# A change to a kernel

A Trainium2 kernel in Tile for eight cores. Each change is traced through the code before it is run; then its result is given, and at the end why.

## The inputs

From the reference program:

~~~python
kernel_name = 'mk_flamingo_gated_d1_seqx_r4_a3a7af'
~~~

The reference program's inputs, by name, type and shape, before any split over the cores:

~~~text
x: bfloat16 [16, 256, 256]
ctx_1024: bfloat16 [16, 256, 256]
g_xattn: bfloat16 [1]
g_ffn: bfloat16 [1]
L0_xattn_wq: bfloat16 [256, 256]
L0_xattn_wk: bfloat16 [256, 256]
L0_xattn_wv: bfloat16 [256, 256]
L0_ffn_Wg: bfloat16 [8, 256]
L0_ffn_W1: bfloat16 [8, 704, 256]
L0_ffn_W2: bfloat16 [8, 704, 256]
L0_ffn_W3: bfloat16 [8, 256, 704]
~~~

## The kernel

This version passes the check below.

~~~python
import concourse.bass as bass
from concourse import mybir
from concourse.dve_ops import TENSOR_MUL_SAT, TENSOR_SCALAR_MUL_SAT
from concourse.libnrt import ArmIdentity, fabric_of
F32 = mybir.dt.float32
BF = mybir.dt.bfloat16
FH = mybir.dt.float16
I32 = mybir.dt.int32
U32 = mybir.dt.uint32
AF = mybir.ActivationFunctionType
ALU = mybir.AluOpType
AX = mybir.AxisListType
ET = mybir.EngineType
GROUPS = [list(range(8))]
BIG = 3.0e38
def input_shard_spec():
    ax = ("core_a", "core_b", "hbm")
    return {
        "x": (ax, None, None),
        "ctx_1024": (ax, None, None),
        "L0_ffn_W1": (ax, None, None),
        "L0_ffn_W2": (ax, None, None),
        "L0_ffn_W3": (ax, None, None),
    }
def chip_arms():
    arms = {}
    for k in range(128):
        a = ArmIdentity(k, n=128)
        arms[a.logical] = a
    return arms
def kernel(tc, ins, outs):
    nc = tc.nc
    x_d, c_d = ins["x"], ins["ctx_1024"]
    w1_d, w2_d, w3_d = ins["L0_ffn_W1"], ins["L0_ffn_W2"], ins["L0_ffn_W3"]
    out_d = outs[0]
    V, A, G, T, SP = nc.vector, nc.scalar, nc.gpsimd, nc.tensor, nc.sync
    arms, fab = chip_arms(), fabric_of(None)
    def root_of(arm):
        t = arms[arm.logical - arm.logical % 8].pa
        return t, fab.reachable_engines(arm.pa.rid, arm.pa.se_id, t.rid, t.se_id)
    with tc.sbuf_pool(name="sb", bufs=1) as sb, tc.psum_pool(name="ps", bufs=1) as pp:
        def tl(name, shape, dt, **kw):
            return sb.tile(shape, dt, name=name, **kw)
        bank = [pp.tile([128, 512], F32, name=f"bank{i}") for i in range(8)]
        def bv(i, dt=F32):
            return bank[i][:] if dt == F32 else bank[i][:].bitcast(dt)
        cyc = [0, 1, 2, 3, 4, 5]
        def nxt():
            i = cyc.pop(0)
            cyc.append(i)
            return i
        with tc.manual_schedule(engines={ET.PE, ET.Activation, ET.DVE, ET.Pool}):
            wc = tl("wc", [128, 11, 256], BF, tag="r3")
            w3 = tl("w3", [128, 2, 704], BF, tag="r0")
            gx = tl("gx", [128, 2], BF)
            wg = tl("wg", [8, 256], BF)
            def warm(n, i=None):
                for _ in range(n):
                    T.matmul(bv(7)[:, 64:512] if i is None else bv(i), lhsT=zz[:, 0:128], rhs=zz[:, 0:448 if i is None else 512], start=True, stop=True)
            wqk = tl("wqk", [128, 3, 2, 256], BF, tag="r2")
            xb = tl("xb", [128, 2, 2, 256], BF)
            cb = tl("cb", [128, 2, 2, 256], BF)
            for i, nm in ((0, "L0_xattn_wq"), (1, "L0_xattn_wk")):
                (SP, A)[i].dma_start(out=wqk[:, i, :, :], in_=ins[nm][:, :].rearrange("(t p) h -> p t h", p=128))
            SP.dma_start(out=cb[:].rearrange("p b j d -> p b (j d)"), in_=c_d[:, :, :].rearrange("b (p j) d -> p b (j d)", j=2))
            A.dma_start(out=xb[:].rearrange("p b j d -> p b (j d)"), in_=x_d[:, :, :].rearrange("b (p j) d -> p b (j d)", j=2))
            SP.dma_start(out=wc[:, 1:6, :], in_=w1_d[0, 0:640, :].rearrange("(p j) d -> p j d", j=5))
            A.dma_start(out=wqk[:, 2, :, :], in_=ins["L0_xattn_wv"][:, :].rearrange("(t p) h -> p t h", p=128))
            SP.dma_start(out=wc[:, 6:11, :], in_=w2_d[0, 0:640, :].rearrange("(p j) d -> p j d", j=5))
            SP.dma_start(out=w3[:], in_=w3_d[0, :, :].rearrange("(t p) h -> p t h", p=128))
            cs, xs = [cb[:, b] for b in range(2)], [xb[:, b] for b in range(2)]
            idb = tl("idb", [128, 128], BF)
            idh = tl("idh", [128, 128], FH)
            ones = tl("ones", [128, 128], BF)
            tri = tl("tri", [128, 128], BF)
            io256 = tl("io256", [128, 256], BF)
            io512 = tl("io512", [128, 512], FH)
            io8 = tl("io8", [128, 8], F32)
            iof = tl("iof", [128, 512], F32, tag="q1")
            zz = tl("zz", [128, 512], BF)
            mh = tl("mh", [128, 4], F32)
            z8 = tl("z8", [128, 8], F32)
            ci = tl("ci", [128, 4], I32)
            wT = tl("wT", [128, 22, 128], BF)
            w3T = tl("w3T", [128, 6, 2, 128], BF)
            WT1 = tl("WT1", [128, 8, 1536], BF)
            WT2 = tl("WT2", [128, 8, 1280], BF)
            W3 = tl("W3", [128, 8, 1536], BF)
            ev = tl("ev", [128, 8, 2, 2, 256], BF)
            V.memset(zz[:], 0.0)
            V.memset(mh[:], -0.5)
            V.memset(z8[:], 0.0)
            for i, v in enumerate((1, 2, 256, 768)):
                V.memset(ci[:, i:i + 1], v)
            dum = tl("dum", [128, 2], F32)
            A.activation(out=dum[:], in_=mh[:, 0:2], func=AF.Tanh)
            G.memset(ones[:], 1.0)
            G.affine_select(out=idb[:], in_=ones[:], compare_op=ALU.is_equal, fill=0.0, base=0,
                            pattern=[[1, 128]], channel_multiplier=-1)
            G.dma_start(out=wg[:], in_=ins["L0_ffn_Wg"][:, :])
            G.dma_start(out=wc[0:64, 0, :], in_=w1_d[0, 640:704, :])
            G.dma_start(out=wc[64:128, 0, :], in_=w2_d[0, 640:704, :])
            G.memset(w3T[64:128, 5, :, :], 0.0)
            G.dma_start(out=gx[:, 0:1], in_=ins["g_xattn"][:].unsqueeze(0).broadcast_to([128, 1]))
            G.dma_start(out=gx[:, 1:2], in_=ins["g_ffn"][:].unsqueeze(0).broadcast_to([128, 1]))
            G.tensor_copy(out=idh[:], in_=idb[:])
            G.affine_select(out=tri[:], in_=ones[:], compare_op=ALU.is_ge, fill=0.0, base=0,
                            pattern=[[1, 128]], channel_multiplier=-1)
            for i in range(6):
                T.matmul(bv(i), lhsT=zz[:, 0:128], rhs=zz[:], start=True, stop=True)
            why = "a group has 256 tokens and 512 pairs"
            _, cr = nc.values_load_multi_w_load_instructions(
                ci[0:1, 0:4], engines=(ET.Activation, ET.DVE, ET.PE), min_val=1, max_val=768, skip_runtime_bounds_check_because=why)
            c1, c2, c256, c768 = cr
            gs = tl("gs", [8, 1], F32)
            wgc = tl("wgc", [8, 256], BF)
            wgf = tl("wgf", [8, 256], F32)
            wgh = tl("wgh", [8, 2, 256], BF)
            wgT = tl("wgT", [128, 2, 2, 8], BF)
            A.activation(out=wgc[:], in_=wg[:], func=AF.Identity, scale=-1.0 / 256, accum_out=gs[:])
            A.activation(out=wgh[:, 0, :], in_=wg[:], func=AF.Identity, bias=gs[:])
            th = tl("th", [128, 2], F32)
            G.tensor_scalar(out=wgf[:], in0=wg[:], scalar1=gs[:], scalar2=None, op0=ALU.add)
            G.tensor_tensor(out=wgh[:, 1, :], in0=wgf[:], in1=wgh[:, 0, :], op=ALU.subtract)
            wcoll = tc.collective(replica_groups=GROUPS, shared_outs=[WT1[:], WT2[:], W3[:]], sems=3, stream="w")
            wcc = wcoll.__enter__()
            def w_tr(blocks, p):
                for i, (t, j) in enumerate(blocks):
                    T.transpose(p[:, i * 128:(i + 1) * 128], wc[:, j, t * 128:(t + 1) * 128], idb[:])
            def w_out(eng, o0, n, p):
                eng(out=wT[:, o0:o0 + n, :].rearrange("p j q -> p (j q)"), in_=p[:, 0:n * 128])
            wqkT = tl("wqkT", [128, 3, 2, 256], BF, tag="r1")
            cx = [tl(f"cx{b}", [128, 2, 2, 2, 128], BF) for b in range(2)]
            def tr_qkv(i, p):
                for ht in range(2):
                    for dt in range(2):
                        T.transpose(p[:, ht * 256 + dt * 128: ht * 256 + dt * 128 + 128],
                                    wqk[:, i, dt, ht * 128:(ht + 1) * 128], idb[:])
            def tr_cx(b, p):
                for w, src in enumerate((cs[b], xs[b])):
                    for dt in range(2):
                        for j in range(2):
                            o = ((w * 2 + dt) * 2 + j) * 128
                            T.transpose(p[:, o:o + 128], src[:, j, dt * 128:(dt + 1) * 128], idb[:])
            def cx_out(b, w, p):
                A.copy(out=cx[b][:, w, :, :, :].rearrange("p t j q -> p (t j q)"), in_=p[:, w * 512:w * 512 + 512])
            for i in (1, 0):
                tr_qkv(i, bv(2, BF)[:, i * 512:(i + 1) * 512])
            V.tensor_copy(out=wqkT[:, 0:2, :, :].rearrange("p i a b -> p (i a b)"), in_=bv(2, BF))
            warm(1, 6)
            tr_cx(0, bv(3, BF))
            cx_out(0, 0, bv(3, BF))
            cx_out(0, 1, bv(3, BF))
            warm(1, 7)
            pm = [bv(m)[:, 0:256] for m in (1, 2)]
            for m in range(2):
                for k in range(2):
                    T.matmul(pm[m], lhsT=wqkT[:, 1, k, m * 128:(m + 1) * 128], rhs=wqkT[:, 0, k, :], start=k == 0, stop=k == 1)
            tr_cx(1, bv(4, BF))
            tr_qkv(2, bv(5, BF)[:, 0:512])
            for hl in range(2):
                for dt in range(2):
                    T.transpose(bv(3, BF)[:, (hl * 2 + dt) * 8:(hl * 2 + dt) * 8 + 8], wgh[:, hl, dt * 128:(dt + 1) * 128], idb[0:8, 0:8])
            for t in range(2):
                w_tr([(t, j) for j in range(1, 6)], bv(7 - t, BF))
            w_tr([(0, 0), (1, 0)], bv(5, BF)[:, 512:768])
            st = tl("st", [128, 4, 6], F32)
            mv = tl("mv", [128, 4, 2], F32)
            rs = tl("rs", [128, 4], F32)
            ms = tl("ms", [128, 2], F32)
            Mh = tl("Mh", [128, 2, 2, 256], BF, tag="q0")
            def x_stat(*qs):
                for q in qs:
                    V.bn_stats(out=st[:, q, :], in_=xs[q // 2][:, q % 2, :])
            def x_agg(b):
                for q in (b * 2, b * 2 + 1):
                    V.bn_aggr(out=mv[:, q, :], in_=st[:, q, :])
            def x_rs(b):
                r = rs[:, b * 2:b * 2 + 2]
                V.tensor_scalar(out=r, in0=mv[:, b * 2:b * 2 + 2, 1], scalar1=1e-5, scalar2=None, op0=ALU.add)
                G.tensor_tensor(out=r, in0=r, in1=mh[:, 0:2], op=ALU.pow)
            for m in range(2):
                V.tensor_reduce(out=ms[:, m:m + 1], in_=pm[m], axis=AX.X, op=ALU.add)
            V.tensor_scalar(out=ms[:], in0=ms[:], scalar1=-1.0 / 256, scalar2=None, op0=ALU.mult)
            for m in range(2):
                A.activation(out=Mh[:, 0, m, :], in_=pm[m], func=AF.Identity, bias=ms[:, m:m + 1])
            for m in range(2):
                V.scalar_tensor_tensor(out=Mh[:, 1, m, :], in0=pm[m], scalar=ms[:, m:m + 1],
                                       in1=Mh[:, 0, m, :], op0=ALU.add, op1=ALU.subtract)
            V.tensor_copy(out=wgT[:].rearrange("p a b c -> p (a b c)"), in_=bv(3, BF)[:, 0:32])
            cx_out(1, 0, bv(4, BF))
            A.copy(out=wqkT[:, 2, :, :].rearrange("p a b -> p (a b)"), in_=bv(5, BF)[:, 0:512])
            w_out(V.tensor_copy, 2, 5, bv(7, BF))
            w_out(V.tensor_copy, 7, 5, bv(6, BF))
            w_out(A.copy, 0, 2, bv(5, BF)[:, 512:768])
            winc1 = wcc.remote_dma_broadcast_einops(
                WT1[:], wT[:, 0:12, :].rearrange("p j q -> p (j q)"), remote_sem=wcc.sems[0], repeat="R p f -> S p R f")
            GW = [tl(f"GW{b}", [128, 2, 2, 256], BF) for b in range(2)]
            vv = [tl(f"vv{b}", [128, 2, 256], FH) for b in range(2)]
            Pt = [tl(f"P{b}", [128, 2, 256], FH) for b in range(2)]
            nb = [tl(f"nb{b}", [128, 2], F32) for b in range(2)]
            sm = [tl(f"sm{b}", [128, 2], F32) for b in range(2)]
            wu = tl("wu", [128, 2, 16], BF)
            vw = [tl(f"vw{b}", [128, 2, 2, 8], FH) for b in range(2)]
            pGv = [bv(i).rearrange("p (m d) -> p m d", m=2) for i in (0, 5)]
            pv = [bv(4 - b) for b in range(2)]
            plv = [[bv(1)[:, 0:256], bv(2)[:, 0:256]], [bv(0)[:, 0:256], bv(1)[:, 0:256]]]
            pu = bv(6)[:, 128:144]
            def gw_mm(b):
                for m in range(2):
                    n = 0
                    for hl in range(2):
                        for k in range(2):
                            T.matmul(pGv[b][:, m, :], lhsT=Mh[:, hl, k, m * 128:(m + 1) * 128],
                                     rhs=cx[b][:, 0, k, :, :].rearrange("p j q -> p (j q)"), start=n == 0, stop=n == 3)
                            n += 1
            def gw_hi(b):
                A.copy(out=GW[b][:, 0, :, :], in_=pGv[b])
            def gw_lo(b):
                V.tensor_tensor(out=GW[b][:, 1, :, :], in0=pGv[b], in1=GW[b][:, 0, :, :], op=ALU.subtract)
            def logits(b, hl):
                for j in range(2):
                    for k in range(2):
                        T.matmul(plv[b][j], lhsT=cx[b][:, 1, k, j, :], rhs=GW[b][:, hl, k, :], start=hl + k == 0, stop=hl + k == 2)
            def s_red(b, j):
                V.tensor_reduce(out=nb[b][:, j:j + 1], in_=plv[b][j], axis=AX.X, op=ALU.max)
            def s_exp(b, j):
                V.scalar_tensor_tensor(out=nb[b][:, j:j + 1], in0=nb[b][:, j:j + 1], scalar=-1.0,
                                       in1=rs[:, b * 2 + j:b * 2 + j + 1], op0=ALU.mult, op1=ALU.mult)
                A.activation(out=Pt[b][:, j, :], in_=plv[b][j], func=AF.Exp, bias=nb[b][:, j:j + 1],
                             scale=rs[:, b * 2 + j:b * 2 + j + 1], accum_out=sm[b][:, j:j + 1])
            def vw_evac(b):
                ps = bv(6 + b)
                V.tensor_copy(out=vw[b][:, 0, :, :].rearrange("p j e -> p (j e)"), in_=ps[:, 0:16])
                V.tensor_tensor(out=vw[b][:, 1, :, :].rearrange("p j e -> p (j e)"), in0=ps[:, 0:16],
                                in1=vw[b][:, 0, :, :].rearrange("p j e -> p (j e)"), op=ALU.subtract)
            def pv_mm(b):
                for j in range(2):
                    for k in range(2):
                        T.matmul(pv[b][:, j * 256:(j + 1) * 256], lhsT=cx[b][:, 0, k, j, :], rhs=wqk[:, 2, k, :], start=k == 0, stop=k == 1)
            def vv_out(b):
                A.copy(out=vv[b][:].rearrange("p j d -> p (j d)"), in_=pv[b])
            def vw_mm(b):
                ps = bv(6 + b)
                for j in range(2):
                    n = 0
                    for k in range(2):
                        for hl in range(2):
                            T.matmul(ps[:, j * 8:j * 8 + 8], lhsT=cx[b][:, 0, k, j, :], rhs=wu[:, hl, k * 8:k * 8 + 8], start=n == 0, stop=n == 3)
                            n += 1
            gw_mm(0)
            gw_hi(0)
            x_stat(0)
            gw_mm(1)
            gw_hi(1)
            gw_lo(0)
            logits(0, 0)
            logits(0, 1)
            x_stat(1)
            x_agg(0)
            x_rs(0)
            s_red(0, 0)
            s_red(0, 1)
            G.iota(iof[:], pattern=[[1, 512]], base=1, channel_multiplier=0,
                   allow_small_or_imprecise_dtypes=True)
            G.tensor_scalar(out=io8[:], in0=iof[:, 0:8], scalar1=-1.0, scalar2=None, op0=ALU.add)
            G.tensor_copy(out=io256[:], in_=iof[:, 0:256])
            G.tensor_copy(out=io512[:], in_=iof[:])
            cx_out(1, 1, bv(4, BF))
            A.activation(out=th[:], in_=gx[:], func=AF.Tanh)
            for m in range(2):
                n = 0
                for k in range(2):
                    for hl in range(2):
                        T.matmul(pu[:, m * 8:m * 8 + 8], lhsT=wqkT[:, 2, k, m * 128:(m + 1) * 128], rhs=wgT[:, hl, k, :],
                                 start=n == 0, stop=n == 3)
                        n += 1
            V.tensor_copy(out=wu[:, 0, :], in_=pu)
            V.tensor_tensor(out=wu[:, 1, :], in0=pu, in1=wu[:, 0, :], op=ALU.subtract)
            w_tr([(0, j) for j in range(6, 11)], bv(3, BF))
            w_out(A.copy, 12, 5, bv(3, BF))
            w_tr([(1, j) for j in range(6, 11)], bv(7, BF))
            s_exp(0, 0)
            s_exp(0, 1)
            w_out(A.copy, 17, 5, bv(7, BF))
            winc2 = wcc.remote_dma_broadcast_einops(
                WT2[:], wT[:, 12:22, :].rearrange("p j q -> p (j q)"), remote_sem=wcc.sems[1], repeat="R p f -> S p R f")
            gw_lo(1)
            pv_mm(0)
            vw_mm(0)
            logits(1, 0)
            logits(1, 1)
            w3p, w3q = bv(3, BF), bv(7, BF)[:, 512:1024]
            def w3_tr(js):
                for j in js:
                    for dt in range(2):
                        o = (j * 2 + dt) * 128
                        if j < 4:
                            T.transpose(w3p[:, o:o + 128], w3[:, dt, 0:640].rearrange("p (q j) -> p j q", j=5)[:, j, :], idb[:])
                        elif j == 4:
                            T.transpose(w3q[:, o - 1024:o - 896], w3[:, dt, 0:640].rearrange("p (q j) -> p j q", j=5)[:, j, :], idb[:])
                        else:
                            T.transpose(w3q[0:64, o - 1024:o - 896], w3[:, dt, 640:704], idb[:])
            def w3_out(a, n, eng):
                if a < 4:
                    eng(out=w3T[:, a:a + n, :, :].rearrange("p j t q -> p (j t q)"), in_=w3p[:, a * 256:(a + n) * 256])
                else:
                    eng(out=w3T[:, 4, :, :].rearrange("p t q -> p (t q)"), in_=w3q[:, 0:256])
                    eng(out=w3T[0:64, 5, :, :].rearrange("p t q -> p (t q)"), in_=w3q[0:64, 256:512])
            def w3_send():
                wi = wcc.remote_dma_broadcast_einops(
                    W3[:], w3T[:].rearrange("p j t q -> p (j t q)"), remote_sem=wcc.sems[2], repeat="R p f -> S p R f")
                wcc.wait_inc(wcc.sems[0], winc1, acquire=[WT1[:]])
                wcc.wait_inc(wcc.sems[1], winc2, acquire=[WT2[:]])
                wcc.wait_inc(wcc.sems[2], wi, acquire=[W3[:]])
                wcoll.__exit__(None, None, None)
            PT = [tl(f"PT{b}", [128, 2, 2, 128], FH) for b in range(2)]
            x1 = [tl(f"x1_{b}", [128, 2, 256], F32) for b in range(2)]
            xtb = [tl(f"xtb{b}", [128, 2, 256], BF) for b in range(2)]
            S = [tl(f"S{b}", [128, 2, 8, 256], BF) for b in range(2)]
            rank = [tl(f"rank{b}", [128, 24], F32) for b in range(2)]
            oh = [tl(f"oh{b}", [128, 2, 2, 8], BF) for b in range(2)]
            wts = [tl(f"wts{b}", [128, 2, 2], F32) for b in range(2)]
            po_ = [None, None]
            mx8 = [tl(f"mx8{b}", [128, 2, 8], F32) for b in range(2)]
            ix8 = [tl(f"ix8{b}", [128, 2, 8], U32) for b in range(2)]
            msk = [tl(f"msk{b}", [128, 2, 8], BF) for b in range(2)]
            posm = [tl(f"posm{b}", [128, 2, 8], F32) for b in range(2)]
            st2 = [tl(f"st2{b}", [128, 2, 6], F32) for b in range(2)]
            mv2 = [tl(f"mv2{b}", [128, 2, 2], F32) for b in range(2)]
            rs2 = [tl(f"rs2{b}", [128, 2], F32) for b in range(2)]
            nbm = [tl(f"nbm{b}", [128, 2], F32) for b in range(2)]
            nbi = [tl(f"nbi{b}", [128, 2, 8], I32) for b in range(2)]
            bas = [tl(f"bas{b}", [128, 8], F32) for b in range(2)]
            def st_scale(b, j):
                V.reciprocal(out=sm[b][:, j:j + 1], in_=sm[b][:, j:j + 1])
                V.tensor_scalar(out=Pt[b][:, j, :], in0=Pt[b][:, j, :], scalar1=sm[b][:, j:j + 1], scalar2=th[:, 0:1],
                                op0=ALU.mult, op1=ALU.mult)
            pPT = [[bv(2, FH)[:, 0:256], bv(5, FH)[:, 0:256]], [bv(2, FH)[:, 0:256], bv(2, FH)[:, 256:512]]]
            def st_tr(b, j):
                for kt in range(2):
                    T.transpose(pPT[b][j][:, kt * 128:kt * 128 + 128], Pt[b][:, j, kt * 128:(kt + 1) * 128], idh[:])
            def st_pt(b, j, eng):
                eng(out=PT[b][:, j, :, :].rearrange("p a c -> p (a c)"), in_=pPT[b][j])
            def st_pv(b):
                po = bv((4, 5)[b]).rearrange("p (j d) -> p j d", j=2)
                po_[b] = po
                ps = bv(6 + b)
                for j in range(2):
                    o = ps[:, 16 + j * 8:24 + j * 8]
                    n = 0
                    for k in range(2):
                        for hl in range(2):
                            T.matmul(o, lhsT=cx[b][:, 1, k, j, :], rhs=wgT[:, hl, k, :], start=n == 0, stop=False)
                            n += 1
                    for kt in range(2):
                        for hl in range(2):
                            n += 1
                            T.matmul(o, lhsT=PT[b][:, j, kt, :], rhs=vw[b][:, hl, kt, :], start=False, stop=n == 8)
            def st_pvo(b):
                po = po_[b]
                for j in range(2):
                    T.matmul(po[:, j, :], lhsT=idb[:], rhs=xs[b][:, j, :], start=True, stop=False)
                    for kt in range(2):
                        T.matmul(po[:, j, :], lhsT=PT[b][:, j, kt, :], rhs=vv[b][:, kt, :], start=False, stop=kt == 1)
            def st_top(b):
                ps = bv(6 + b)
                for j in range(2):
                    V.max(out=mx8[b][:, j, :], in_=ps[:, 16 + j * 8:24 + j * 8])
                for j in range(2):
                    V.max_index(out=ix8[b][:, j, :], in_max=mx8[b][:, j, :], in_values=ps[:, 16 + j * 8:24 + j * 8])
            def st_oh(b):
                V.tensor_tensor(out=oh[b][:], in0=io8[:].unsqueeze(1).unsqueeze(1).broadcast_to([128, 2, 2, 8]),
                                in1=ix8[b][:, :, 0:2].unsqueeze(3).broadcast_to([128, 2, 2, 8]), op=ALU.is_equal)
                V.tensor_tensor(out=msk[b][:], in0=oh[b][:, :, 0, :], in1=oh[b][:, :, 1, :], op=ALU.add)
            def st_rank(b):
                ps = bv(6 + b)
                T.matmul(ps[:, 32:40], lhsT=tri[:], rhs=msk[b][:, 0, :], start=True, stop=True)
                T.matmul(ps[:, 40:48], lhsT=tri[:], rhs=msk[b][:, 1, :], start=True, stop=False)
                T.matmul(ps[:, 40:48], lhsT=ones[:], rhs=msk[b][:, 0, :], start=False, stop=True)
                for j in range(2):
                    T.matmul(ps[:, 48:56], lhsT=ones[:], rhs=msk[b][:, j, :], start=j == 0, stop=j == 1)
            def st_stat(b):
                for j in range(2):
                    V.bn_stats(out=st2[b][:, j, :], in_=po_[b][:, j, :])
            def st_agg(b):
                for j in range(2):
                    V.bn_aggr(out=mv2[b][:, j, :], in_=st2[b][:, j, :])
                V.tensor_scalar(out=rs2[b][:], in0=mv2[b][:, :, 1], scalar1=1e-5, scalar2=None, op0=ALU.add)
                G.tensor_tensor(out=rs2[b][:], in0=rs2[b][:], in1=mh[:, 0:2], op=ALU.pow)
            def st_pos(b):
                ps = bv(6 + b)
                V.tensor_tensor(out=posm[b][:], in0=ps[:, 32:48].rearrange("p (j e) -> p j e", j=2), in1=msk[b][:], op=ALU.mult)
                V.tensor_scalar(out=nbi[b][:, 0, :], in0=ps[:, 48:56], scalar1=1.0, scalar2=None, op0=ALU.max)
            def st_rcopy(b):
                A.copy(out=rank[b][:], in_=bv(6 + b)[:, 32:56])
            def st_nbm(b):
                V.scalar_tensor_tensor(out=nbm[b][:], in0=mv2[b][:, :, 0], scalar=-1.0, in1=rs2[b][:], op0=ALU.mult, op1=ALU.mult)
            def st_xtb(b, js=(0, 1)):
                for j in js:
                    if b == 0 and j == 0:
                        V.tensor_scalar(out=xtb[b][:, j, :], in0=po_[b][:, j, :], scalar1=rs2[b][:, j:j + 1], scalar2=nbm[b][:, j:j + 1],
                                        op0=ALU.mult, op1=ALU.add)
                        continue
                    A.activation(out=xtb[b][:, j, :], in_=po_[b][:, j, :], func=AF.Identity, bias=nbm[b][:, j:j + 1], scale=rs2[b][:, j:j + 1])
            def st_x1(b):
                A.copy(out=x1[b][:], in_=po_[b])
            def st_bas(b):
                cnt = rank[b][:, 16:24]
                V.tensor_tensor_scan(out=bas[b][:], data0=cnt, data1=z8[:], initial=0.0, op0=ALU.add, op1=ALU.add)
                V.tensor_tensor(out=bas[b][:], in0=bas[b][:], in1=cnt, op=ALU.subtract)
                V.tensor_copy(out=nbi[b][:, 1, :], in_=bas[b][:])
                V.scalar_tensor_tensor(out=wts[b][:], in0=mx8[b][:, :, 0:2], scalar=th[:, 1:2],
                                       in1=rs2[b][:].unsqueeze(2).broadcast_to([128, 2, 2]), op0=ALU.mult, op1=ALU.mult)
            def st_S(b, eng, es):
                for e in es:
                    for j in range(2):
                        eng.tensor_scalar(out=S[b][:, j, e, :], in0=io256[:], scalar1=posm[b][:, j, e:e + 1], scalar2=None, op0=ALU.is_equal)
            def load_regs(b, row, engines, lo, hi):
                r = []
                for i in range(2):
                    _, q = nc.values_load_multi_w_load_instructions(
                        nbi[b][0:1, row, i * 4:i * 4 + 4], engines=engines, min_val=lo, max_val=hi, skip_runtime_bounds_check_because=why)
                    r += list(q)
                return r
            def set_shapes(b, en):
                n = load_regs(b, 0, (en.engine,), 1, 256)
                for i in (0, 4):
                    if en is T:
                        T.move_shape([T.shape_register(b * 8 + i + q) for q in range(4)],
                                     [[(c1, n[i + q]), (c1, c1), (c1, c1), (c1, c1)] for q in range(4)])
                    else:
                        en.move_shape([en.shape_register(b * 16 + i + q) for q in range(4)],
                                      [[(c1, n[i + q]), (c256, c2), (c1, c1), (c1, c1)] for q in range(4)])
                        en.move_shape([en.shape_register(b * 16 + 8 + i + q) for q in range(4)],
                                      [[(c1, n[i + q]), (c768, c2), (c1, c1), (c1, c1)] for q in range(4)])
            hp = [tl(f"h{e}", [128, 6, 3, 256], BF, tag=f"r{e}") for e in range(4)]
            hs = [hp[e // 3][:, :, e % 3, :] for e in range(12)]
            yT = [tl(f"yT{b}", [128, 2, 768], BF) for b in range(2)]
            Sw = [tl(f"Sw{b}", [128, 2, 2, 512], BF, tag="Sw") for b in range(2)]
            swT = [tl(f"swT{b}", [128, 4, 2, 128], BF, tag=f"q{b}") for b in range(2)]
            yv = [tl(f"yv{b}", [128, 4, 256], BF) for b in range(2)]
            pos = [tl(f"pos{b}", [128, 2, 2], F32) for b in range(2)]
            tmp = tl("tmp", [128, 2, 2, 8], F32)
            xgs = {}
            def gather(g, e, bk=None, full=False):
                Rn = T.shape_register(g * 8 + e)
                p = bv(nxt() if bk is None else bk).rearrange("p (t n) -> p t n", t=2)
                for dt in range(2):
                    for j in range(2):
                        T.matmul(p[:, dt, :].shape_from_register(Rn), lhsT=xtb[g][:, j, dt * 128:(dt + 1) * 128],
                                 rhs=S[g][:, j, e, :].shape_from_register(Rn), start=j == 0, stop=j == 1)
                xg = tl("xg", [128, 2, 256], BF, tag="xg", bufs=8)
                R = A.shape_register(g * 16 + e)
                if full:
                    A.copy(out=xg[:], in_=p)
                else:
                    A.activation(out=xg[:].shape_from_register(R), in_=p.shape_from_register(R), func=AF.Copy)
                xgs[g, e] = xg
            def ffn_m(g, e, up):
                Rn = T.shape_register(g * 8 + e)
                xg = xgs[g, e]
                h = hs[(g * 8 + e) % 12]
                for pr in range(3):
                    p = bv(nxt()).rearrange("p (q n) -> p q n", q=2)
                    for q in range(2):
                        i = pr * 2 + q
                        for k in range(2):
                            if i == 5:
                                lw = WT1[:, e, k * 128 + 64 * up:k * 128 + 64 * up + 128]
                            elif up:
                                lw = WT2[:, e, (k * 5 + i) * 128:(k * 5 + i + 1) * 128]
                            else:
                                lw = WT1[:, e, (2 + k * 5 + i) * 128:(3 + k * 5 + i) * 128]
                            T.matmul(p[:, q, :].shape_from_register(Rn), lhsT=lw, rhs=xg[:, k, :].shape_from_register(Rn), start=k == 0, stop=k == 1)
                    hv = h[:, pr * 2:pr * 2 + 2, 0:256]
                    if up:
                        R2 = V.shape_register(g * 16 + 8 + e)
                        V.custom_op(TENSOR_MUL_SAT, out=hv.shape_from_register(R2), in0=p.shape_from_register(V.shape_register(g * 16 + e)),
                                    in1=hv.shape_from_register(R2), s0=BIG, s1=-BIG)
                    else:
                        A.activation(out=hv.shape_from_register(A.shape_register(g * 16 + 8 + e)),
                                     in_=p.shape_from_register(A.shape_register(g * 16 + e)), func=AF.Silu)
            def gate(g, e):
                ffn_m(g, e, 0)
            def up(g, e):
                ffn_m(g, e, 1)
            ysem = tc.alloc_semaphore("ysem")
            def ffn_b(g, es, base):
                for e in es:
                    Rn = T.shape_register(g * 8 + e)
                    Wv = W3[:, e, :].rearrange("p (j t q) -> p j t q", t=2, q=128)
                    i = nxt()
                    p = bv(i).rearrange("p (t n) -> p t n", t=2)
                    for dt in range(2):
                        for blk in range(6):
                            T.matmul(p[:, dt, :].shape_from_register(Rn), lhsT=Wv[:, blk, dt, :],
                                     rhs=hs[(g * 8 + e) % 12][:, blk, 0:256].shape_from_register(Rn), start=blk == 0, stop=blk == 5)
                    with tc.tile_critical(name="y_out", done={(ysem, 1): [bank[i], yT[g]]}):
                        V.custom_op(TENSOR_SCALAR_MUL_SAT, out=yT[g][:, :, bass.ds(base[e], 256)].shape_from_register(V.shape_register(g * 16 + 8 + e)),
                                    in0=p.shape_from_register(V.shape_register(g * 16 + e)),
                                    s0=1.0, s1=1.0, imm2=BIG).then_inc(ysem, 1)
            def sw_pos(g):
                t = rank[g][:, 0:16].rearrange("p (j e) -> p j e", j=2)
                V.tensor_tensor(out=t, in0=t, in1=bas[g][:].unsqueeze(1).broadcast_to([128, 2, 8]), op=ALU.add)
                V.tensor_tensor(out=tmp[:], in0=t.unsqueeze(2).broadcast_to([128, 2, 2, 8]), in1=oh[g][:], op=ALU.mult)
                V.tensor_reduce(out=pos[g][:], in_=tmp[:], axis=AX.X, op=ALU.add)
            def sw_build(g, j):
                for k in range(2):
                    V.tensor_scalar(out=Sw[g][:, k, j, :], in0=io512[:], scalar1=pos[g][:, j, k:k + 1], scalar2=wts[g][:, j, k:k + 1],
                                    op0=ALU.is_equal, op1=ALU.mult)
            def sw_tr(g, engs):
                for hf in range(2):
                    p = bv(nxt())
                    for s in range(2):
                        for j in range(2):
                            c = (s * 2 + j) * 128
                            for k in range(2):
                                T.matmul(p[:, c:c + 128], lhsT=Sw[g][:, k, j, (hf * 2 + s) * 128:(hf * 2 + s + 1) * 128], rhs=idb[:],
                                         start=k == 0, stop=k == 1)
                    engs[hf](out=swT[g][:, hf * 2:hf * 2 + 2, :, :].rearrange("p a b c -> p (a b c)"), in_=p)
            def y_tr(g):
                for hf in range(2):
                    p = bv(nxt(), BF)[:, 0:512]
                    for s in range(2):
                        for dt in range(2):
                            T.transpose(p[:, (s * 2 + dt) * 128:(s * 2 + dt + 1) * 128],
                                        yT[g][:, dt, (hf * 2 + s) * 128:(hf * 2 + s + 1) * 128], idb[:])
                    (A.copy if hf == 0 else V.tensor_copy)(out=yv[g][:, hf * 2:hf * 2 + 2, :].rearrange("p a b -> p (a b)"), in_=p)
            def combine(g, j):
                po = bv(nxt())[:, 0:256]
                for s in range(4):
                    T.matmul(po, lhsT=swT[g][:, s, j, :], rhs=yv[g][:, s, :], start=s == 0, stop=s == 3)
                res = tl(f"res{g}_{j}", [128, 256], BF)
                V.tensor_tensor(out=res[:], in0=po, in1=x1[g][:, j, :], op=ALU.add)
                return res
            ov = out_d[:, :, :].rearrange("(r b) (p j) d -> b j p r d", b=2, j=2)
            def send(g, pieces):
                res = [combine(g, j) for j in range(2)]
                for arm in tc.SwitchCoreId([ET.Pool], n=128):
                    r = arm.logical % 8
                    t, m = root_of(arm)
                    for j, p0, p1, sem in pieces:
                        cc.remote_dma(ev[p0:p1, r, g, j, :], res[j][p0:p1, :], remote_sem=cc.sems[sem],
                                      pid=t.pnc, routing_id=t.rid, dma_engine_mask=m)
                    if r == 0:
                        tot = sum(bin(root_of(arms[arm.logical + q])[1]).count("1") for q in range(8))
                        for j, p0, p1, sem in pieces:
                            cc.wait_inc(cc.sems[sem], tot, acquire=[ev[p0:p1, :, g, j, :]])
                for j, p0, p1, sem in pieces:
                    SP.dma_start(out=ov[g, j][p0:p1], in_=ev[p0:p1, :, g, j, :])
            st_scale(0, 0)
            st_tr(0, 0)
            st_pt(0, 0, A.copy)
            st_scale(0, 1)
            w3_tr(range(0, 4))
            st_tr(0, 1)
            st_pt(0, 1, A.copy)
            vv_out(0)
            vw_mm(1)
            vw_evac(0)
            w3_tr((4, 5))
            w3_out(0, 2, A.copy)
            w3_out(2, 2, A.copy)
            w3_out(4, 2, A.copy)
            w3_send()
            x_stat(2, 3)
            x_agg(1)
            x_rs(1)
            s_red(1, 0)
            s_red(1, 1)
            st_pv(0)
            st_top(0)
            s_exp(1, 0)
            s_exp(1, 1)
            A.activation(out=dum[:], in_=th[:], func=AF.Silu)
            st_pvo(0)
            st_oh(0)
            st_rank(0)
            st_stat(0)
            st_agg(0)
            vw_evac(1)
            pv_mm(1)
            warm(4)
            st_pos(0)
            st_S(0, V, (0,))
            st_S(0, G, (4,))
            set_shapes(0, T)
            st_nbm(0)
            st_xtb(0)
            st_S(0, V, (1,))
            st_rcopy(0)
            set_shapes(0, A)
            V.reciprocal(out=sm[1][:], in_=sm[1][:])
            for j in range(2):
                V.tensor_scalar(out=Pt[1][:, j, :], in0=Pt[1][:, j, :], scalar1=sm[1][:, j:j + 1], scalar2=th[:, 0:1], op0=ALU.mult, op1=ALU.mult)
            st_S(0, V, (2,))
            st_S(0, G, (5, 6))
            warm(2)
            gather(0, 0, 6)
            gather(0, 1, 5)
            cyc[:] = [1, 0, 6, 2, 3]
            gate(0, 0)
            vv_out(1)
            for j in range(2):
                st_tr(1, j)
            V.tensor_copy(out=PT[1][:].rearrange("p j a c -> p (j a c)"), in_=bv(2, FH)[:, 0:512])
            st_S(0, V, (3,))
            gather(0, 2)
            st_pv(1)
            st_top(1)
            st_pvo(1)
            st_oh(1)
            set_shapes(0, V)
            st_stat(1)
            st_agg(1)
            st_S(0, G, (7,))
            st_rank(1)
            gate(0, 1)
            gather(0, 3)
            st_x1(0)
            cyc.append(4)
            st_pos(1)
            st_S(1, G, (0, 1, 2, 4, 5, 6, 7))
            G.memset(ev[:].rearrange("p a b c d -> p (a b c d)").bitcast(F32), 0.0)
            up(0, 0)
            st_nbm(1)
            st_rcopy(1)
            gate(0, 2)
            gather(0, 4)
            cyc.append(7)
            st_xtb(1)
            up(0, 1)
            gate(0, 3)
            gather(0, 5)
            up(0, 2)
            st_x1(1)
            cyc.append(5)
            gate(0, 4)
            gather(0, 6)
            st_bas(0)
            up(0, 3)
            gate(0, 5)
            gather(0, 7)
            up(0, 4)
            gate(0, 6)
            up(0, 5)
            gate(0, 7)
            up(0, 6)
            set_shapes(1, T)
            set_shapes(1, A)
            gather(1, 0)
            up(0, 7)
            gather(1, 1)
            set_shapes(1, V)
            gate(1, 0)
            gate(1, 1)
            gather(1, 2)
            up(1, 0)
            st_S(1, V, (3,))
            gate(1, 2)
            up(1, 1)
            gather(1, 3)
            up(1, 2)
            gate(1, 3)
            gather(1, 4)
            up(1, 3)
            base = load_regs(0, 1, (ET.DVE,), 0, 512)
            ffn_b(0, (0, 1), base)
            sw_pos(0)
            ffn_b(0, (2, 3), base)
            sw_build(0, 0)
            gate(1, 4)
            gather(1, 5)
            ffn_b(0, (4, 5), base)
            sw_build(0, 1)
            gate(1, 5)
            gather(1, 6)
            ffn_b(0, (6, 7), base)
            st_bas(1)
            up(1, 4)
            sw_tr(0, (A.copy, A.copy))
            sw_pos(1)
            with tc.collective(replica_groups=GROUPS, shared_outs=[ev[:]], sems=6, stream="o") as cc:
                gate(1, 6)
                gather(1, 7)
                y_tr(0)
                up(1, 5)
                up(1, 6)
                send(0, ((0, 0, 128, 0), (1, 0, 128, 1)))
                gate(1, 7)
                sw_build(1, 0)
                sw_build(1, 1)
                base = load_regs(1, 1, (ET.DVE,), 0, 512)
                up(1, 7)
                ffn_b(1, (0, 1, 2, 3), base)
                sw_tr(1, (A.copy, A.copy))
                ffn_b(1, (4, 5, 6, 7), base)
                warm(3, nxt())
                y_tr(1)
                warm(2, nxt())
                send(1, ((0, 0, 64, 2), (0, 64, 128, 3), (1, 0, 64, 4), (1, 64, 128, 5)))
~~~

## The check

Each version is built for the chip and then run in the instruction-level simulator with its race detector on. The run must end, and the outputs must be finite and agree with the reference within bounds. A version can fail by a data race, a semaphore race, a deadlock, NaN or inf, wrong values, a read of memory that it has not written, or a refusal by the build. The simulator fills memory that was never written with NaN and refuses most reads of bytes that still belong to an earlier tile. Tile gives a tile its slot at its first write; tiles of one tag take their slots in the order in which the code first writes them, while other ready work may be reordered; a deadlock over slots is found when the kernel is built.

## Change 1, to the kernel above

~~~diff
--- before.py
+++ after.py
@@ -182,6 +182,7 @@
             for m in range(2):
                 V.tensor_reduce(out=ms[:, m:m + 1], in_=pm[m], axis=AX.X, op=ALU.add)
             V.tensor_scalar(out=ms[:], in0=ms[:], scalar1=-1.0 / 256, scalar2=None, op0=ALU.mult)
+            x_stat(0, 1)
             for m in range(2):
                 A.activation(out=Mh[:, 0, m, :], in_=pm[m], func=AF.Identity, bias=ms[:, m:m + 1])
             for m in range(2):
@@ -203,7 +204,7 @@
             wu = tl("wu", [128, 2, 16], BF)
             vw = [tl(f"vw{b}", [128, 2, 2, 8], FH) for b in range(2)]
             pGv = [bv(i).rearrange("p (m d) -> p m d", m=2) for i in (0, 5)]
-            pv = [bv(4 - b) for b in range(2)]
+            pv = [bv(4 + b) for b in range(2)]
             plv = [[bv(1)[:, 0:256], bv(2)[:, 0:256]], [bv(0)[:, 0:256], bv(1)[:, 0:256]]]
             pu = bv(6)[:, 128:144]
             def gw_mm(b):
@@ -250,15 +251,15 @@
                             n += 1
             gw_mm(0)
             gw_hi(0)
-            x_stat(0)
+            x_stat(2)
             gw_mm(1)
             gw_hi(1)
             gw_lo(0)
             logits(0, 0)
             logits(0, 1)
-            x_stat(1)
             x_agg(0)
             x_rs(0)
+            x_stat(3)
             s_red(0, 0)
             s_red(0, 1)
             G.iota(iof[:], pattern=[[1, 512]], base=1, channel_multiplier=0,
@@ -286,11 +287,13 @@
             winc2 = wcc.remote_dma_broadcast_einops(
                 WT2[:], wT[:, 12:22, :].rearrange("p j q -> p (j q)"), remote_sem=wcc.sems[1], repeat="R p f -> S p R f")
             gw_lo(1)
+            x_agg(1)
+            x_rs(1)
             pv_mm(0)
             vw_mm(0)
             logits(1, 0)
             logits(1, 1)
-            w3p, w3q = bv(3, BF), bv(7, BF)[:, 512:1024]
+            w3p, w3q = bv(3, BF), bv(0, BF)[:, 0:512]
             def w3_tr(js):
                 for j in js:
                     for dt in range(2):
@@ -336,7 +339,7 @@
                 V.reciprocal(out=sm[b][:, j:j + 1], in_=sm[b][:, j:j + 1])
                 V.tensor_scalar(out=Pt[b][:, j, :], in0=Pt[b][:, j, :], scalar1=sm[b][:, j:j + 1], scalar2=th[:, 0:1],
                                 op0=ALU.mult, op1=ALU.mult)
-            pPT = [[bv(2, FH)[:, 0:256], bv(5, FH)[:, 0:256]], [bv(2, FH)[:, 0:256], bv(2, FH)[:, 256:512]]]
+            pPT = [[bv(2, FH)[:, 0:256], bv(2, FH)[:, 256:512]], [bv(2, FH)[:, 0:256], bv(2, FH)[:, 256:512]]]
             def st_tr(b, j):
                 for kt in range(2):
                     T.transpose(pPT[b][j][:, kt * 128:kt * 128 + 128], Pt[b][:, j, kt * 128:(kt + 1) * 128], idh[:])
@@ -558,112 +561,109 @@
             st_pt(0, 1, A.copy)
             vv_out(0)
             vw_mm(1)
+            pv_mm(1)
             vw_evac(0)
-            w3_tr((4, 5))
-            w3_out(0, 2, A.copy)
-            w3_out(2, 2, A.copy)
-            w3_out(4, 2, A.copy)
-            w3_send()
-            x_stat(2, 3)
-            x_agg(1)
-            x_rs(1)
             s_red(1, 0)
             s_red(1, 1)
+            s_exp(1, 0)
+            s_exp(1, 1)
+            vv_out(1)
+            vw_evac(1)
+            w3_out(0, 2, V.tensor_copy)
+            w3_out(2, 2, V.tensor_copy)
+            A.activation(out=dum[:], in_=th[:], func=AF.Silu)
             st_pv(0)
             st_top(0)
-            s_exp(1, 0)
-            s_exp(1, 1)
-            A.activation(out=dum[:], in_=th[:], func=AF.Silu)
             st_pvo(0)
-            st_oh(0)
-            st_rank(0)
+            st_scale(1, 0)
+            w3_tr((4, 5))
             st_stat(0)
             st_agg(0)
-            vw_evac(1)
-            pv_mm(1)
-            warm(4)
+            st_oh(0)
+            warm(3, 1)
+            st_rank(0)
             st_pos(0)
-            st_S(0, V, (0,))
-            st_S(0, G, (4,))
+            st_tr(1, 0)
+            st_scale(1, 1)
             set_shapes(0, T)
+            st_tr(1, 1)
             st_nbm(0)
             st_xtb(0)
+            st_S(0, V, (0,))
+            st_S(0, G, (5,))
+            V.tensor_copy(out=PT[1][:].rearrange("p j a c -> p (j a c)"), in_=bv(2, FH)[:, 0:512])
             st_S(0, V, (1,))
             st_rcopy(0)
             set_shapes(0, A)
-            V.reciprocal(out=sm[1][:], in_=sm[1][:])
-            for j in range(2):
-                V.tensor_scalar(out=Pt[1][:, j, :], in0=Pt[1][:, j, :], scalar1=sm[1][:, j:j + 1], scalar2=th[:, 0:1], op0=ALU.mult, op1=ALU.mult)
-            st_S(0, V, (2,))
-            st_S(0, G, (5, 6))
-            warm(2)
+            warm(2, 1)
             gather(0, 0, 6)
-            gather(0, 1, 5)
+            gather(0, 1, 3)
+            st_pv(1)
+            w3_out(4, 2, A.copy)
+            w3_send()
             cyc[:] = [1, 0, 6, 2, 3]
             gate(0, 0)
-            vv_out(1)
-            for j in range(2):
-                st_tr(1, j)
-            V.tensor_copy(out=PT[1][:].rearrange("p j a c -> p (j a c)"), in_=bv(2, FH)[:, 0:512])
-            st_S(0, V, (3,))
-            gather(0, 2)
-            st_pv(1)
+            st_pvo(1)
+            st_S(0, V, (2,))
             st_top(1)
-            st_pvo(1)
-            st_oh(1)
-            set_shapes(0, V)
             st_stat(1)
             st_agg(1)
-            st_S(0, G, (7,))
+            st_oh(1)
+            st_S(0, V, (3,))
+            st_S(0, G, (6, 7))
             st_rank(1)
+            st_S(0, V, (4,))
+            st_pos(1)
+            st_S(1, V, (0, 1))
+            gather(0, 2)
             gate(0, 1)
+            set_shapes(0, V)
+            st_nbm(1)
+            st_xtb(1)
+            st_rcopy(1)
             gather(0, 3)
-            st_x1(0)
-            cyc.append(4)
-            st_pos(1)
-            st_S(1, G, (0, 1, 2, 4, 5, 6, 7))
-            G.memset(ev[:].rearrange("p a b c d -> p (a b c d)").bitcast(F32), 0.0)
-            up(0, 0)
-            st_nbm(1)
-            st_rcopy(1)
             gate(0, 2)
             gather(0, 4)
             cyc.append(7)
-            st_xtb(1)
-            up(0, 1)
+            st_x1(0)
+            cyc.append(4)
             gate(0, 3)
             gather(0, 5)
-            up(0, 2)
+            gate(0, 4)
+            gather(0, 6)
+            gate(0, 5)
+            gather(0, 7)
             st_x1(1)
             cyc.append(5)
-            gate(0, 4)
-            gather(0, 6)
+            st_S(1, G, (4, 5, 6, 7))
+            st_S(1, V, (2, 3))
             st_bas(0)
-            up(0, 3)
-            gate(0, 5)
-            gather(0, 7)
-            up(0, 4)
             gate(0, 6)
-            up(0, 5)
-            gate(0, 7)
-            up(0, 6)
             set_shapes(1, T)
             set_shapes(1, A)
+            up(0, 0)
+            G.memset(ev[:].rearrange("p a b c d -> p (a b c d)").bitcast(F32), 0.0)
+            gate(0, 7)
+            up(0, 1)
             gather(1, 0)
-            up(0, 7)
+            up(0, 2)
+            gate(1, 0)
+            up(0, 3)
             gather(1, 1)
-            set_shapes(1, V)
-            gate(1, 0)
+            up(0, 4)
             gate(1, 1)
             gather(1, 2)
+            up(0, 5)
+            set_shapes(1, V)
+            gate(1, 2)
+            up(0, 6)
+            gather(1, 3)
+            up(0, 7)
+            gate(1, 3)
             up(1, 0)
-            st_S(1, V, (3,))
-            gate(1, 2)
+            gather(1, 4)
             up(1, 1)
-            gather(1, 3)
             up(1, 2)
-            gate(1, 3)
-            gather(1, 4)
             up(1, 3)
             base = load_regs(0, 1, (ET.DVE,), 0, 512)
             ffn_b(0, (0, 1), base)
~~~

### Trace

1. Hunks in order.
 - `x_stat(0, 1)` is added after the `ms` scaling: DVE, `st` rows 0 and 1.
 - `pv` becomes banks 4 and 5; it was 4 and 3.
 - `x_stat(2)` replaces `x_stat(0)`, and `x_stat(3)` goes after `x_rs(0)`.
 - `x_agg(1)` and `x_rs(1)` follow `gw_lo(1)`.
 - `w3q` moves from the upper half of bank 7 to the lower half of bank 0.
 - `pPT[0][1]` moves from bank 5 to bank 2, FH columns 256:512.
 - The main sequence is reordered: `pv_mm(1)`, `s_exp(1,*)`, `w3_out`, `w3_send`, group 1's softmax, `st_S`, the gathers, gates and ups, with `warm` on bank 1. Tags r0 to r3 and xg, the shape registers and `cyc` are involved.

2. LayerNorm statistics. `st` rows: 0 and 1 by `x_stat(0, 1)`, then 2, then 3. `x_agg(0)` reads 0 and 1, and `x_agg(1)` comes after `x_stat(3)`. `rs[:, 2:4]` is written by `x_rs(1)`, and its first reader is `s_exp(1, 0)`, later in the text. `mh` was set early. Every row has its writer first.

3. Bank 5. Does `pv_mm(1)` overwrite anything live? Earlier users are `tr_qkv(2)` and `w_tr([(0,0),(1,0)])`, copied out by ACT, then `pGv[1]`, read by `gw_hi(1)` and `gw_lo(1)`. Both reads precede `pv_mm(1)`. `vv_out(1)` then reads bank 5 before `st_pvo(1)` writes the residual there. `pPT[0][1]` has left this bank, so `st_tr(0, 1)` no longer touches it. Tile orders same-bank pairs in this order. Bank 4 runs `cx_out(1,1)`, `pv_mm(0)`, `vv_out(0)`, `st_pvo(0)`: clean.

4. Bank 2. `st_tr(0,0)` writes bytes 0 to 511, `st_pt(0,0)` reads them, `st_tr(0,1)` writes bytes 512 to 1023, `st_pt(0,1)` reads those. Could a PE write meet the ACT read in one bank? The PSUM page of the Trainium skill says that different addresses in one bank and quadrant still collide, so a wait is needed. All bank views come from one tile `bank[2]`, and Tile serializes same-bank pairs of two engines within a tensor. A transpose also clears the bank's bits, yet no group is open there: `logits(0,*)` is complete. Group 1's transposes follow both copies, and `V.tensor_copy(out=PT[1]...` follows `st_tr(1, 1)`. The next user is `gather(0, 2)`, after that copy. No loss.

5. Bank 0. `w3q` covers bytes 0 to 1023, exactly `plv[1][0]`. Are the logits dead? `s_red(1,0)` and `s_exp(1,0)` stand before `w3_tr((4, 5))`, which comes after `st_pvo(0)`. Offsets: j=4 gives 0 and 128, j=5 gives 256 and 384 on partitions 0:64; `w3_out(4, 2, A.copy)` reads 0:256, and 256:512 on 0:64. All written. It is called before `gate(0, 0)`, whose second bank is 0 from `[1, 0, 6, 2, 3]`.

6. Bank 3. `w3_tr(range(0, 4))` fills all 1024 BF columns after `w_out(A.copy, 12, 5, ...)`. Two DVE copies take both halves, then `gather(0, 1, 3)` reuses the bank. `pv[1]` no longer uses it, so the earlier need to evacuate before `pv_mm(1)` is gone.

7. Bank 1. `warm(3, 1)` overwrites it with start=True. `plv[1][1]` was last read by `s_exp(1, 1)`, earlier. `warm(2, 1)` precedes `gate(0, 0)`. No group is open.

8. Banks 6 and 7. Bank 6: `vw_mm(0)`, `vw_evac(0)`, `st_pv(0)` columns 16:32, `st_top(0)`, `st_rank(0)` columns 32:56, `st_pos(0)`, `st_rcopy(0)`, then `gather(0, 0, 6)`. Each read precedes the overwrite, and the accumulation groups in each bank are issued one after another. Bank 7: `vw_mm(1)`, `vw_evac(1)`, `st_pv(1)`, `st_top(1)`, `st_rank(1)`, `st_pos(1)`, `st_rcopy(1)`, then `cyc.append(7)`. The residual banks enter the ring only after their last read: 4 after `st_x1(0)`, 5 after `st_xtb(1)` and `st_x1(1)`.

9. Group 1's softmax. `st_scale(1,0)` and `st_scale(1,1)` use `sm[1]` columns filled by the `s_exp` accumulators; each column is inverted once, because the old whole-tile reciprocal is removed. `st_pv(1)` needs `PT[1]`, copied before it, and `vw[1]`, from `vw_evac(1)`. `po_[1]` is assigned in `st_pv(1)`, before `st_pvo(1)` and `st_stat(1)`.

10. Selection matrices. Group 0: DVE 0, 1, 2, 3, 4 and Pool 5, 6, 7; group 1: DVE 0, 1, 2, 3 and Pool 4 to 7. Eight each. Expert 4 of group 0 is built before `gather(0, 4)`; all of group 1 before `gather(1, 0)`. `posm` is written by `st_pos` first. Pool operands are all SBUF.

11. Shape registers. `set_shapes(0, T)` and `(0, A)` precede `gather(0, 0, 6)`; `(0, V)` precedes `up(0, 0)`. `(1, T)` and `(1, A)` precede `gather(1, 0)`; `(1, V)` precedes `up(1, 0)`. Row 0 of `nbi` has been written each time.

12. Tag xg, eight slots. `gather(0, 0..7)` fills eight. The ninth, `gather(1, 0)`, needs the tile of (0,0), last read in `up(0, 0)`: earlier in the text. `gather(1, 1)` needs `up(0, 1)`; `gather(1, 2)` needs `up(0, 2)` and stands after `up(0, 4)`; `gather(1, 3)` stands after `up(0, 6)`; `gather(1, 4)` needs `up(0, 4)`. No cycle.

13. Tags r0 to r3. `hp[0]` is first written in `gate(0, 0)`, after the last `w3` read in `w3_tr((4, 5))`. `hp[1]` waits for `wqkT`, last read for `pu`. `hp[2]` at `gate(0, 6)` waits for `wqk`, last read in `pv_mm(1)`. `hp[3]` at `gate(1, 1)` waits for `wc`, long done. Reuse modulo 12: `gate(1, 4)` takes hs[0], after `ffn_b(0, (0, 1), base)`. Every gate 0..7 and 1,0..3 precedes its up.

14. `w3_send` is later. Could its waits hold up something that it needs? Its input `w3T` comes from two DVE copies, the ACT copy and the early Pool memset, all before it in the text. Their chain runs through `gather(0,0)` and `gather(0,1)`, which need `S[0]` experts 0 and 1 from DVE and the Pool pow of `st_agg(0)`, also earlier. Nothing there reads WT1, WT2 or W3. Each core issues its three sends before the first `wait_inc`, so cores do not wait in a ring. Which engine holds the waits is not printed, but the text order is acyclic for any. Semaphores and counts keep their pairing, and `ev` is still cleared before the "o" collective opens.

15. Weighing. No fault was met. The riskiest new access is `w3q` on the bytes of `plv[1][0]` in bank 0; it is closed by `s_exp(1, 0)` before `w3_tr((4, 5))` and by `w3_out(4, 2, A.copy)` before `gate(0, 0)`. Next is the slot reuse of xg, closed by `up(0, 0)` before `gather(1, 0)`. The forecast is a pass.

Verdict before the run: it passes the check (chance of passing: 88 in 100).

### Result

The version passed the check.

## Why change 1 passed

A near version read memory that it had not written, or went out of bounds:

~~~text
concourse.bass_interp.WorkerFailure: Worker process crashed during simulation: 2 (exit code 1), 3 (exit code 1), 4 (exit code 1), 5 (exit code 1), 6 (exit code 1), 7 (exit code 1), 8 (exit code 1)
Worker 2 raised RuntimeError: Attempt to read data for sbuf tensor rs_250 (id: 43) accessed memory that's uninitialized
(The other workers' errors are in this exception's `raised`, and on stderr.)
~~~

From that version to this one:

~~~diff
--- before.py
+++ after.py
@@ -183,4 +183,5 @@
                 V.tensor_reduce(out=ms[:, m:m + 1], in_=pm[m], axis=AX.X, op=ALU.add)
             V.tensor_scalar(out=ms[:], in0=ms[:], scalar1=-1.0 / 256, scalar2=None, op0=ALU.mult)
+            x_stat(0, 1)
             for m in range(2):
                 A.activation(out=Mh[:, 0, m, :], in_=pm[m], func=AF.Identity, bias=ms[:, m:m + 1])
@@ -251,5 +252,5 @@
             gw_mm(0)
             gw_hi(0)
-            x_stat(0)
+            x_stat(2)
             gw_mm(1)
             gw_hi(1)
@@ -257,7 +258,7 @@
             logits(0, 0)
             logits(0, 1)
-            x_stat(1)
             x_agg(0)
             x_rs(0)
+            x_stat(3)
             s_red(0, 0)
             s_red(0, 1)
@@ -287,4 +288,6 @@
                 WT2[:], wT[:, 12:22, :].rearrange("p j q -> p (j q)"), remote_sem=wcc.sems[1], repeat="R p f -> S p R f")
             gw_lo(1)
+            x_agg(1)
+            x_rs(1)
             pv_mm(0)
             vw_mm(0)
~~~

The easiest place to break was `rs[:, 2:4]`. `s_exp(1, j)` reads it in the `scalar_tensor_tensor` on `nb` and as `scale=rs[...]`. The change removes the old `x_stat(2, 3)`, `x_agg(1)`, `x_rs(1)` that stood before `s_red(1, 0)`. What keeps it right is the new pair `x_agg(1)`, `x_rs(1)` after `gw_lo(1)`, ahead of `s_exp(1, 0)`, fed by `x_stat(2)` and `x_stat(3)`.

The near version lacks exactly these. It has `x_stat(0)` and `x_stat(1)`, no `x_agg(1)` or `x_rs(1)` after `gw_lo(1)`, and the removed block is not in the lines that differ, so it is absent from both versions. Its message names the tensor `rs_250` as uninitialized, which fits `rs` columns 2 and 3 with no writer; the message does not name the reader, but the first one in the code is the DVE `scalar_tensor_tensor` of `s_exp(1, 0)`, whose `nb` the Exp needs as its bias.

The rule, from the task's check and the message: a read of never-written SBUF such as this one is refused. Tile orders a reader behind a writer issued earlier, but supplies no missing writer.

The bank moves hold too: `w3q` overwrites `plv[1][0]` in bank 0 only after `s_exp(1, 0)`, and `w3_out(4, 2, A.copy)` precedes `gate(0, 0)`.

The trace in hindsight. The forecast was right. Step 2 decided it: "`rs[:, 2:4]` is written by `x_rs(1)`", before `s_exp(1, 0)`. It covers the near version's fault, although step 15 ranks bank 0 as riskier.

Step 14's concern that the waits could "hold up something" is empty for these calls: by default `wait_inc` holds no engine, and later accesses to the `acquire` buffers wait. Its "for any" engine conclusion stands.

Step 13's "`hp[2]` at `gate(0, 6)`" agrees with (0·8+6)//3 = 2, and `gate(1, 1)` with 9//3 = 3.

Two phrases of step 14 are wrong, and neither carries the verdict: no engine "holds the waits", and "the ACT copy" is two copies, because `w3_out(4, 2, A.copy)` calls `eng` twice. The pass settles the doubts over banks 0, 2 and 5 and the xg slots for the simulator; the chip was not run.

To carry over. When a change removes a block that computes a per-group statistic and rewrites it earlier, check that every column the later readers take still has its whole chain of writers issued before the first read.
